# A change to a kernel

A Trainium2 kernel in Tile for eight cores. Each change is traced through the code before it is run; then its result is given, and at the end why.

## The inputs

From the reference program:

~~~python
kernel_name = 'mk_xattn_ffn_d2_seqx_r8_758b27'
~~~

The reference program's inputs, by name, type and shape, before any split over the cores:

~~~text
x: bfloat16 [32, 64, 512]
ctx_4096: bfloat16 [32, 64, 512]
L0_ffn_lora_A: bfloat16 [8, 16, 512]
L0_ffn_lora_B: bfloat16 [8, 512, 16]
L0_ffn_W: bfloat16 [512, 512]
L0_ffn_bias: bfloat16 [512]
L0_ffn_lora_weights: bfloat16 [8]
L1_xattn_Wq: bfloat16 [512, 512]
L1_xattn_bq: bfloat16 [512]
L1_xattn_Wk: bfloat16 [512, 128]
L1_xattn_bk: bfloat16 [128]
L1_xattn_Wv: bfloat16 [512, 128]
L1_xattn_bv: bfloat16 [128]
L1_xattn_Wo: bfloat16 [512, 512]
L1_xattn_bo: bfloat16 [512]
L1_ffn_gate_w: bfloat16 [512, 8]
L1_ffn_up_w: bfloat16 [512, 1024]
L1_ffn_down_w: bfloat16 [1024, 512]
L1_ffn_fc1_w: bfloat16 [512, 256]
L1_ffn_fc2_w: bfloat16 [256, 512]
L1_ffn_expert_w: bfloat16 [256, 256]
L1_ffn_ln_gamma: bfloat16 [512]
L1_ffn_ln_beta: bfloat16 [512]
~~~

## The kernel

This version passes the check below. Parts that the changes do not touch are left out, as marked.

~~~python
import numpy as np
import ml_dtypes
import concourse.bass as bass
import concourse.tile as tile
from concourse import mybir
from concourse.libnrt import PhysicalAddress
from concourse.replica_groups import get_dma_mask_from_physical, logical_to_physical_core_id
BF = mybir.dt.bfloat16
F32 = mybir.dt.float32
ACT = mybir.ActivationFunctionType
ALU = mybir.AluOpType
AX = mybir.AxisListType
def input_shard_spec():
    s = ("core_a", "core_b", "hbm")
    return {"x": (s, None, None), "ctx_4096": (s, None, None)}
def _consts():
    P = 128
    t = np.arange(64)
    c = {}
    c["ident"] = np.eye(P)
    re = np.cos(2 * np.pi * np.outer(t, np.arange(32)) / 64)
    im = -np.sin(2 * np.pi * np.outer(t, np.arange(32)) / 64)
# ... lines 23 to 35 left out
    IA = np.zeros((2, 2, 32, 2, 64))
    IB = np.zeros((2, 2, 32, 2, 64))
# ... lines 38 to 50 left out
    FW = np.zeros((2, 64, 2, 2, 64))
    FU = np.zeros((2, 64, 2, 2, 64))
    ure, uim = re.copy(), im.copy()
    ure[63] = -re[:63].sum(0)
    uim[63] = -im[:63].sum(0)
    for b in range(2):
        FW[b, :, b, 0], FW[b, :, b, 1] = re, im
        FU[b, :, b, 0], FU[b, :, b, 1] = ure, uim
    c["FU"] = FU.reshape(P, 256)
    c["FW"] = FW.reshape(P, 256)
    w = np.full(64, 2.0)
    w[0] = 1.0
    cs = (w[:, None] * np.cos(2 * np.pi * np.outer(f, t) / 128)) / 128
    sn = (w[:, None] * np.sin(2 * np.pi * np.outer(f, t) / 128)) / 128
    ny = ((-1.0) ** t) / 128
    IA = np.zeros((2, 64, 2, 2, 64))
    IB = np.zeros((2, 64, 2, 2, 64))
    for b in range(2):
# ... lines 69 to 73 left out
        IB[:, 0, b, b] = 0
    c["IA2"] = IA.reshape(P, 256)
    c["IB2"] = IB.reshape(P, 256)
    sel = np.zeros((2, 64, 2, 64))
    for b in range(2):
# ... lines 79 to 92 left out
    gi = np.zeros((P, 4, 128))
    for g in range(4):
        gi[g, g] = 1.0
    c["gind"] = gi.reshape(P, 512)
    c["ones"] = np.ones((P, 256))
    off, cols, o = {}, [], 0
    for k, v in c.items():
        off[k] = (o, o + v.shape[1])
        o += v.shape[1]
        cols.append(v)
    return np.concatenate(cols, 1).astype(ml_dtypes.bfloat16), off
HOP = 0.2
_PAR = (0.0, 0.25)
ENG = {
    "PE": mybir.EngineType.PE,
    "DVE": mybir.EngineType.DVE,
    "ACT": mybir.EngineType.Activation,
    "POOL": mybir.EngineType.Pool,
    "SP": mybir.EngineType.SP,
}
class Bank:
    def __init__(self):
        self.t = None
        self.uses = 0
class Plan:
    def __init__(self, banks):
        self.ops = []
        self.free = list(banks)
        self.wr = {}
        self.rd = {}
        self.ready = {}
        self.late = 0
    def op(self, eng, fn, r=(), w=(), lat=0.0, after=()):
        i = len(self.ops)
        deps = set(after)
        t0 = 0.0
        for k in r:
            if k in self.wr:
                deps.add(self.wr[k])
            t0 = max(t0, self.ready.get(k, 0.0))
        for k in w:
            if k in self.wr:
                deps.add(self.wr[k])
            deps.update(self.rd.get(k, ()))
        for k in w:
            self.wr[k] = i
            self.rd[k] = []
        for k in r:
            if k not in w:
                self.rd.setdefault(k, []).append(i)
        banks = []
        for k in list(r) + list(w):
            if isinstance(k, Bank) and k not in banks:
                banks.append(k)
                k.uses += 1
        self.ops.append(dict(eng=eng, fn=fn, deps=deps, t0=t0, banks=banks, lat=lat, late=self.late))
        return i
    def run(self, lag=0.0, quant=0.25):
        ops = self.ops
        n = len(ops)
        succ = [[] for _ in range(n)]
        for i, o in enumerate(ops):
            for d in o["deps"]:
                succ[d].append(i)
        tail = [0.0] * n
        for i in reversed(range(n)):
            c = min(ops[i]["eng"].values()) + ops[i]["lat"]
            tail[i] = c + max([HOP + tail[s] for s in succ[i]], default=0.0)
        for i in range(n):
            tail[i] -= lag * ops[i]["late"]
        left = [len(o["deps"]) for o in ops]
        ready = {i for i in range(n) if not left[i]}
        efree = {"POOL": 9.5, "ACT": 1.3, "PE": 0.0}
        est = [o["t0"] for o in ops]
        who = [None] * n
        end = [0.0] * n
        bfree = [(0.0, b) for b in self.free]
        log = []
        while ready:
            best = None
            for i in ready:
                o = ops[i]
                need = sum(1 for b in o["banks"] if b.t is None)
                if need > len(bfree):
                    continue
                tb = sorted(x[0] for x in bfree)[need - 1] + HOP if need else 0.0
                for e, c in o["eng"].items():
                    t = max(o["t0"], efree.get(e, 0.0), tb)
                    for d in o["deps"]:
                        t = max(t, end[d] + (HOP if who[d] != e or ops[d]["lat"] else (0.0 if e == "PE" else 0.13)))
                    key = (round(t / quant) if len(o["eng"]) == 1 else round((t + c - min(o["eng"].values())) / quant), -tail[i], t + c)
                    if best is None or key < best[0]:
                        best = (key, i, e, t, c)
            if best is None:
                raise RuntimeError("no op fits the free banks")
            _, i, e, t, c = best
            ready.discard(i)
            o = ops[i]
            for b in o["banks"]:
                if b.t is None:
                    bfree.sort(key=lambda x: x[0])
                    b.t = bfree.pop(0)[1]
            o["fn"](e)
            who[i], end[i] = e, t + c + o["lat"]
            efree[e] = t + c
            log.append((t, c, e, i))
            for b in o["banks"]:
                b.uses -= 1
                b.end = max(getattr(b, "end", 0.0), t + c)
                if b.uses == 0:
                    bfree.append((b.end, b.t))
            for s in succ[i]:
                left[s] -= 1
                if not left[s]:
                    ready.add(s)
        return log, max(end)
def kernel(tc, ins, outs):
    nc = tc.nc
# ... lines 211 to 213 left out
    NCOL = cdata.shape[1]
    SPL = coff["IA1"][0]
    SPL2 = coff["FW"][0]
    engs = {"PE": nc.tensor, "DVE": nc.vector, "ACT": nc.scalar, "POOL": nc.gpsimd, "SP": nc.sync}
    with (
        tc.sbuf_pool(name="wts", bufs=1) as wp,
        tc.sbuf_pool(name="act", bufs=1) as ap,
        tc.psum_pool(name="ps", bufs=1) as pp,
        tc.manual_schedule(engines=set(ENG.values())),
    ):
        nc.scalar.preload_act_table_set("natural_log_exp_and_others")
        res = [pp.tile([128, 512], F32, name=f"res{i}", tag=f"res{i}") for i in range(2)]
        P = Plan([pp.tile([128, 512], F32, name=f"bk{i}", tag=f"bk{i}") for i in range(6)])
        op = P.op
        uid = [0]
        def sb(shape, dt=BF, name="t"):
            uid[0] += 1
            return ap.tile(shape, dt, name=f"{name}{uid[0]}")
        def psb(b):
            return b.t[:].bitcast(BF)
        cst = wp.tile([128, NCOL], BF, name="cst")
        x_sb = ap.tile([128, 2, 512], BF, name="x_sb")
        c_sb = ap.tile([128, 2, 512], BF, name="c_sb")
        xv = ins["x"].rearrange("(i b) t d -> (b t) i d", i=2)
        cv = ins["ctx_4096"].rearrange("(i b) t d -> (b t) i d", i=2)
        rows = wp.tile([128, 1920], BF, name="rows")
        nc.vector.memset(rows[:], 0.0)
        eps = wp.tile([128, 1], F32, name="eps")
        nc.vector.memset(eps[:], 1e-5)
        nc.sync.dma_start(out=x_sb[:, 0, :], in_=xv[:, 0, :])
        nc.sync.dma_start(out=cst[:, 0:SPL], in_=cdram[:, 0:SPL])
        nc.sync.dma_start(out=c_sb[:], in_=cv)
        nc.sync.dma_start(out=x_sb[:, 1, :], in_=xv[:, 1, :])
        nc.sync.dma_start(out=cst[:, SPL:SPL2], in_=cdram[:, SPL:SPL2])
        nc.sync.dma_start(out=cst[:, SPL2:], in_=cdram[:, SPL2:])
        RT = P.ready
        RT.update(x0=2.3, c1=2.6, ctx=3.5, x1=3.9, c2=4.4, c3=5.8)
        def C(k):
            a, b = coff[k]
            return cst[:, a:b]
        def CB(k, b):
            a = coff[k][0] + b * 128
            return cst[:, a : a + 128]
        ident = C("ident")
        ones = C("ones")
        def load_w(name, kch, n, eng, t):
            tl = wp.tile([128, kch, n], BF, name="w_" + name)
            eng.dma_start(out=tl[:], in_=ins[name].rearrange("(k p) n -> p k n", p=128))
            RT[name] = t
            return tl
        la = wp.tile([128, 512], BF, name="la")
        lw8 = wp.tile([1, 8], BF, name="lw8")
        nc.gpsimd.dma_start(out=lw8[:], in_=ins["L0_ffn_lora_weights"].rearrange("(o n) -> o n", o=1))
        nc.gpsimd.dma_start(out=la[:], in_=ins["L0_ffn_lora_A"].rearrange("n r d -> (n r) d"))
        lb = wp.tile([128, 4, 8, 16], BF, name="lb")
        lbv = ins["L0_ffn_lora_B"].rearrange("n (k p) r -> p k n r", p=128)
        for k in range(4):
            nc.gpsimd.dma_start(out=lb[:, k], in_=lbv[:, k])
        RT.update(lw8=3.0, la=5.0, lb=10.0)
        def load_row(name, o, n):
            nc.gpsimd.dma_start(out=rows[0:1, o : o + n], in_=ins[name].rearrange("(o n) -> o n", o=1))
            RT[name] = 12.5
            return rows[:, o : o + n]
        b0 = load_row("L0_ffn_bias", 0, 512)
        bk = load_row("L1_xattn_bk", 1536, 128)
        bv = load_row("L1_xattn_bv", 1664, 128)
        bqg = rows[:, 1792:1920]
        nc.gpsimd.dma_start(
            out=rows[0:4, 1792:1920].rearrange("g (h d) -> g h d", h=8),
            in_=ins["L1_xattn_bq"].rearrange("(h g d) -> g h d", h=8, g=4),
# ... lines 284 to 291 left out
        wo = wp.tile([128, 4, 512], BF, name="wo")
        wov = ins["L1_xattn_Wo"].rearrange("(h g d) n -> g h d n", h=8, g=4)
        for g in range(4):
            nc.sync.dma_start(out=wo[:, g, :], in_=wov[g])
        RT["wo"] = 14.0
        gate = load_w("L1_ffn_gate_w", 4, 8, nc.gpsimd, 16.0)
        gam = wp.tile([128, 512], BF, name="gam")
        nc.gpsimd.dma_start(
            out=gam[:], in_=ins["L1_ffn_ln_gamma"].rearrange("(o n) -> o n", o=1).to_broadcast([128, 512])
        )
        RT["gam"] = 17.0
        def mm(o, l, r_, s, e, **kw):
            nc.tensor.matmul(o, lhsT=l, rhs=r_, start=s, stop=e, skip_group_check=True, **kw)
        def pec(n, k=1):
            return {"PE": k * (n / 1700.0 + 0.005)}
        def act(n):
            return 0.06 + n / 1200.0
        def evac(n, bf_src=False):
            return {"ACT": act(n), "DVE": 0.07 + n / (1920.0 if bf_src else 960.0) + 0.1}
        def copy(e, o, i_):
            if e == "ACT":
                nc.scalar.copy(out=o, in_=i_)
            else:
                nc.vector.tensor_copy(out=o, in_=i_)
        kf = sb([128, 2, 2, 512])
        uf = sb([128, 2, 2, 2, 512])
        for i in range(2):
            for j, nm in enumerate(("F1", "F1s")):
                p = Bank()
                op(pec(512), lambda e, p=p, nm=nm, i=i: mm(p.t[:], C(nm), c_sb[:, i, :], True, True), r=["ctx", "c1"], w=[p])
                op(evac(512), lambda e, p=p, i=i, j=j: copy(e, kf[:, i, j, :], p.t[:]), r=[p], w=[("kf", i, j)])
        for i in range(2):
            def fres(e, i=i):
                mm(res[i][:], ident, x_sb[:, i, :], True, False)
                mm(res[i][:], C("sel63"), c_sb[:, i, :], False, False)
            op(pec(512, 2), fres, r=[f"x{i}", "ctx", "c1", "c3"], w=[("res", i)])
        for i in range(2):
            for b in range(2):
                p = Bank()
                op(pec(512), lambda e, p=p, i=i, b=b: mm(p.t[:], CB("FU", b), c_sb[:, i, :], True, True), r=["ctx", "c2"], w=[p])
                op(evac(512), lambda e, p=p, i=i, b=b: copy(e, uf[:, 0, i, b, :], p.t[:]), r=[p], w=[("uf", i, b)])
        for hf in range(2):
            op(
                {"SP": 0.1},
                lambda e, hf=hf: nc.sync.dma_start(
                    out=uf[64 * hf : 64 * hf + 64, 1].rearrange("p i b n -> p (i b n)"),
                    in_=uf[64 - 64 * hf : 128 - 64 * hf, 0].rearrange("p i b n -> p (i b n)"),
                ),
                r=[("uf", i, b) for i in range(2) for b in range(2)],
                w=[("ufs", hf)],
                lat=2.5,
            )
        late = {}
        def loads(e):
            late["fc1"] = load_w("L1_ffn_fc1_w", 4, 256, nc.sync, 0)
            late["ew"] = load_w("L1_ffn_expert_w", 2, 256, nc.sync, 0)
            late["fc2"] = load_w("L1_ffn_fc2_w", 2, 512, nc.sync, 0)
            late["up"] = load_w("L1_ffn_up_w", 4, 1024, nc.sync, 0)
            late["down"] = load_w("L1_ffn_down_w", 8, 512, nc.sync, 0)
        op({"SP": 0.5}, loads, r=[("ufs", 0), ("ufs", 1)], w=["late"], lat=0.0)
        P.ready.update(fc1=16.5, ew=17.0, fc2=18.5, up=21.0, down=24.0)
        cf8 = sb([1, 8, 16])
        op(
            {"DVE": 0.1},
            lambda e: nc.vector.tensor_scalar(
                out=cf8[:],
                in0=lw8[:].rearrange("p (n o) -> p n o", o=1).to_broadcast([1, 8, 16]),
                scalar1=2.0,
                scalar2=None,
                op0=ALU.mult,
            ),
            r=["lw8"],
            w=["cf8"],
        )
        pcf = Bank()
        coef = sb([128, 1], F32)
        op(
            pec(64),
            lambda e: mm(pcf.t[:, 0:1], cf8[:].rearrange("p n r -> p (n r)"), ones[0:1, 0:1], True, True),
            r=["cf8", "c3"],
            w=[pcf],
        )
        op({"DVE": 0.1}, lambda e: nc.vector.tensor_copy(out=coef[:], in_=pcf.t[:, 0:1]), r=[pcf], w=["coef"])
        pbt = Bank()
        def lbtr(e):
            for k in range(4):
                nc.tensor.transpose(
                    psb(pbt)[:, k * 128 : (k + 1) * 128], lb[:, k].rearrange("p n r -> p (n r)"), ident
                )
        op(pec(128, 4), lbtr, r=["lb", "c1"], w=[pbt])
        lbt = sb([128, 512])
        op(
            {"ACT": act(512)},
            lambda e: nc.scalar.activation(out=lbt[:], in_=psb(pbt)[:, 0:512], func=ACT.Copy, scale=coef[:]),
            r=[pbt, "coef"],
            w=["lbt"],
        )
        weff = sb([128, 4, 512])
        for k in range(4):
            p = Bank()
            def fw(e, p=p, k=k):
                for o in range(4):
                    mm(p.t[:, o * 128 : (o + 1) * 128], w0[:, o, k * 128 : (k + 1) * 128], ident, o == 0, False)
            op(pec(128, 4), fw, r=["L0_ffn_W", "c1"], w=[p])
            op(
# ... lines 397 to 416 left out
            def ctr(e, p=p, i=i):
                for k in range(4):
                    nc.tensor.transpose(psb(p)[:, k * 128 : (k + 1) * 128], c_sb[:, i, k * 128 : (k + 1) * 128], ident)
# ... lines 420 to 429 left out
        op({"DVE": 0.07}, lambda e: nc.vector.tensor_copy(out=mh[:], in_=C("mh")), r=["c3"], w=["mh"])
        pk = Bank()
        def fk(e):
            mm(pk.t[:, 0:256], bk, ones[:, 0:256], True, False)
            for k in range(4):
                mm(pk.t[:, 0:256], wk[:, k, :], cT[:, k].rearrange("p i t -> p (i t)"), False, k == 3)
        op(pec(256, 5), fk, r=["L1_xattn_Wk", "L1_xattn_bk", ("cT", 0), ("cT", 1), "c3"], w=[pk])
        kbd = sb([128, 4, 2, 64])
        for h in range(2):
            def fkb(e, h=h):
                o = kbd[:, :, h, :]
                s = pk.t[:, 0:256].rearrange("p (b t) -> p b t", b=4)
                nc.scalar.activation(out=o, in_=s, func=ACT.Copy, scale=mh[:, h : h + 1])
            op({"ACT": act(256)}, fkb, r=[pk, "mh"], w=[("kbd", h)])
        pv_ = Bank()
        def fv(e):
            for b in range(4):
                mm(pv_.t[:, b * 128 : b * 128 + 128], ones[:, 0:128], bv, b == 0, False)
            for b in range(4):
                for k in range(4):
                    for hf in range(2):
                        mm(
                            pv_.t[64 * hf : 64 * hf + 64, b * 128 : b * 128 + 128],
                            cT[:, k, b // 2, (b % 2) * 64 : (b % 2) * 64 + 64],
                            wv[:, k, :],
                            False,
                            k == 3,
                        )
        op(pec(128, 20), fv, r=["L1_xattn_Wv", "L1_xattn_bv", ("cT", 0), ("cT", 1), "c3"], w=[pv_])
        vbd = sb([128, 16, 32])
        op(
            {"DVE": 0.65},
            lambda e: nc.vector.tensor_tensor(
                out=vbd[:],
                in0=pv_.t[:].rearrange("p (j c) -> p j c", j=16),
                in1=C("m2").rearrange("p (o c) -> p o c", o=1).to_broadcast([128, 16, 32]),
                op=ALU.mult,
            ),
            r=[pv_, "c3"],
            w=["vbd"],
        )
        ewT = sb([128, 2, 256])
        pe_ = Bank()
        def fe(e):
            for m in range(2):
                for l in range(2):
                    nc.tensor.transpose(
                        psb(pe_)[:, m * 256 + l * 128 : m * 256 + (l + 1) * 128],
                        late["ew"][:, l, m * 128 : (m + 1) * 128],
                        ident,
                    )
        op(pec(128, 4), fe, r=["late", "ew"], w=[pe_])
        op(
            evac(512, True),
            lambda e: copy(e, ewT[:].rearrange("p m l -> p (m l)"), psb(pe_)[:, 0:512]),
            r=[pe_],
            w=["ewT"],
        )
        G = sb([128, 2, 512])
        for l in range(2):
            p = Bank()
            def fg(e, p=p, l=l):
                for m in range(2):
                    mm(p.t[:], ewT[:, m, l * 128 : (l + 1) * 128], late["fc2"][:, m, :], m == 0, m == 1)
            op(pec(512, 2), fg, r=["ewT", "late", "fc2"], w=[p])
            op(evac(512), lambda e, p=p, l=l: copy(e, G[:, l, :], p.t[:]), r=[p], w=[("G", l)])
        def stats(i, tag, src, keys):
            st = sb([128, 6], F32)
            mv = sb([128, 2], F32)
            r1 = sb([128, 1], F32)
            r2 = sb([128, 1], F32)
            op({"DVE": 0.6}, lambda e: nc.vector.bn_stats(out=st[:], in_=src()), r=keys, w=[(tag, "st", i)])
            op({"DVE": 0.1}, lambda e: nc.vector.bn_aggr(out=mv[:], in_=st[:]), r=[(tag, "st", i)], w=[(tag, "mv", i)])
            op(
                {"ACT": 0.19},
                lambda e: nc.scalar.activation(out=r1[:], in_=mv[:, 1:2], func=ACT.Ln, bias=eps[:]),
                r=[(tag, "mv", i)],
                w=[(tag, "r1", i)],
            )
            op(
                {"ACT": 0.19},
                lambda e: nc.scalar.activation(out=r2[:], in_=r1[:], func=ACT.Exp, scale=-0.5),
                r=[(tag, "r1", i)],
                w=[(tag, "r", i)],
            )
            return mv, r2
        def ln(i, tag, src, keys, cost):
            mv, r = stats(i, tag, src, keys)
            h = sb([128, 512])
            op(
                {"DVE": cost},
                lambda e: nc.vector.tensor_scalar(
                    out=h[:], in0=src(), scalar1=mv[:, 0:1], scalar2=r[:], op0=ALU.subtract, op1=ALU.mult
                ),
                r=keys + [(tag, "mv", i), (tag, "r", i)],
                w=[(tag, "h", i)],
            )
            return h
        def transp(i, tag, h, key, after=None):
            p = Bank()
            hT = sb([128, 4, 128])
            def f(e):
                for k in range(4):
                    nc.tensor.transpose(psb(p)[:, k * 128 : (k + 1) * 128], h[:, k * 128 : (k + 1) * 128], ident)
            op(pec(128, 4), f, r=[key], w=[p])
            op(
                evac(512, True),
                lambda e: copy(e, hT[:], psb(p)[:, 0:512].rearrange("p (k t) -> p k t", k=4)),
                r=[p],
                w=[(tag, "T", i)],
            )
            return hT
        def brow(i, row, key):
            op(pec(512), lambda e: mm(res[i][:], ones[:, 0:128], row, False, False), r=[key, "c3"], w=[("res", i)])
        def bc(t, n=64):
            return t.rearrange("p (s o) -> p s o", o=1).to_broadcast([128, 8, n])
        mine = ap.tile([128, 2, 512], BF, name="mine")
        fin = []
        def l0_attn(i):
            q = ln(i, "q", lambda: x_sb[:, i, :], [f"x{i}"], 0.35)
            p = Bank()
            qf = sb([128, 512])
            prod = sb([128, 2, 512])
            op(pec(512), lambda e: mm(p.t[:], C("F1"), q[:], True, True), r=[("q", "h", i), "c1"], w=[p])
            op({"ACT": act(512)}, lambda e: nc.scalar.copy(out=qf[:], in_=p.t[:]), r=[p], w=[("qf", i)])
            op(
                {"DVE": 0.62},
                lambda e: nc.vector.tensor_tensor(
                    out=prod[:],
                    in0=qf[:].rearrange("p (o n) -> p o n", o=1).to_broadcast([128, 2, 512]),
                    in1=kf[:, i],
                    op=ALU.mult,
                ),
                r=[("qf", i), ("kf", i, 0), ("kf", i, 1)],
                w=[("prod", i)],
            )
            pc = Bank()
            def fc(e):
                for cc in range(4):
                    sl = slice(cc * 128, (cc + 1) * 128)
                    mm(pc.t[:, sl], prod[:, 0, sl], C("IA1"), True, False)
                    mm(pc.t[:, sl], prod[:, 1, sl], C("IB1"), False, True)
            op(pec(128, 8), fc, r=[("prod", i), "c2"], w=[pc])
            m8 = sb([128, 8, 8], F32)
            nm = sb([128, 8], F32)
            e8 = sb([128, 8, 8], F32)
            s8 = sb([128, 8], F32)
            bb = sb([128, 8], F32)
            M = sb([128, 8, 64])
            D = sb([128, 8, 64])
            Wn = sb([128, 512])
            def fmax(e):
                for s in range(8):
                    nc.vector.max(out=m8[:, s, :], in_=pc.t[:, s * 64 : (s + 1) * 64])
            op({"DVE": 1.05}, fmax, r=[pc], w=[("m8", i)])
            op(
                {"DVE": 0.08},
                lambda e: nc.vector.tensor_scalar(out=nm[:], in0=m8[:, :, 0], scalar1=-1.0, scalar2=None, op0=ALU.mult),
                r=[("m8", i)],
                w=[("nm", i)],
            )
            op(
                {"DVE": 0.135},
                lambda e: nc.vector.tensor_tensor(out=e8[:], in0=m8[:], in1=bc(nm[:], 8), op=ALU.add),
                r=[("m8", i), ("nm", i)],
                w=[("e8", i)],
            )
            op(
                {"ACT": 0.2},
                lambda e: nc.scalar.activation(out=e8[:], in_=e8[:], func=ACT.Exp),
                r=[("e8", i)],
                w=[("e8", i)],
            )
            v3 = lambda: pc.t[:].rearrange("p (s l) -> p s l", s=8)
            op(
                {"DVE": 0.62},
                lambda e: nc.vector.tensor_tensor(
                    out=M[:], in0=v3(), in1=m8[:, :, 7:8].to_broadcast([128, 8, 64]), op=ALU.is_ge
                ),
                r=[pc, ("m8", i)],
                w=[("M", i)],
            )
            op(
                {"DVE": 0.15},
                lambda e: nc.vector.tensor_reduce(out=s8[:], in_=e8[:], axis=AX.X, op=ALU.add),
                r=[("e8", i)],
                w=[("s8", i)],
            )
            op(
                {"ACT": 0.19},
                lambda e: nc.scalar.activation(out=s8[:], in_=s8[:], func=ACT.Ln),
                r=[("s8", i)],
                w=[("s8", i)],
            )
            op(
                {"DVE": 0.08},
                lambda e: nc.vector.tensor_tensor(out=bb[:], in0=nm[:], in1=s8[:], op=ALU.subtract),
                r=[("nm", i), ("s8", i)],
                w=[("bb", i)],
            )
            op(
                {"DVE": 0.62},
                lambda e: nc.vector.tensor_tensor(out=D[:], in0=v3(), in1=bc(bb[:]), op=ALU.add),
                r=[pc, ("bb", i)],
                w=[("D", i)],
            )
            op(
                {"ACT": act(512)},
                lambda e: nc.scalar.activation(out=D[:], in_=D[:], func=ACT.Exp),
                r=[("D", i)],
                w=[("D", i)],
            )
            op(
                {"DVE": 0.34},
                lambda e: nc.vector.tensor_tensor(
                    out=Wn[:], in0=D[:].rearrange("p s l -> p (s l)"), in1=M[:].rearrange("p s l -> p (s l)"), op=ALU.mult
                ),
                r=[("D", i), ("M", i)],
                w=[("Wn", i)],
            )
            wt = transp(i, "wt", Wn, ("Wn", i))
            for b in range(2):
                p2 = Bank()
                wf = sb([128, 512])
                pr = sb([128, 2, 512])
                op(
                    pec(512),
                    lambda e, p2=p2, b=b: mm(p2.t[:], CB("FW", b), wt[:].rearrange("p k t -> p (k t)"), True, True),
                    r=[("wt", "T", i), "c3"],
                    w=[p2],
                )
                op(
                    {"ACT": act(512)},
                    lambda e, p2=p2, wf=wf: nc.scalar.copy(out=wf[:], in_=p2.t[:]),
                    r=[p2],
                    w=[("wf", i, b)],
                )
                for j in range(2):
                    op(
                        {"DVE": 0.34},
                        lambda e, wf=wf, pr=pr, b=b, j=j: nc.vector.tensor_tensor(
                            out=pr[:, j], in0=wf[:], in1=uf[:, j, i, b, :], op=ALU.mult
                        ),
                        r=[("wf", i, b), ("uf", i, b)] + ([("ufs", 0), ("ufs", 1)] if j else []),
                        w=[("pr", i, b, j)],
                    )
                    op(
                        pec(512),
                        lambda e, pr=pr, b=b, j=j: mm(res[i][:], CB(("IA2", "IB2")[j], b), pr[:, j], False, False),
                        r=[("pr", i, b, j), "c3"],
                        w=[("res", i)],
                    )
        def l0_ffn(i):
            h = ln(i, "h1", lambda: res[i][:], [("res", i)], 0.72)
            hT = transp(i, "h1", h, ("h1", "h", i))
            brow(i, b0, "L0_ffn_bias")
            def f(e):
                for k in range(4):
                    mm(res[i][:], hT[:, k, :], weff[:, k, :], False, False)
            op(pec(512, 4), f, r=[("h1", "T", i)] + [("weff", k) for k in range(4)], w=[("res", i)])
        def l1_attn(i):
            h = ln(i, "h2", lambda: res[i][:], [("res", i)], 0.72)
            pq = Bank()
            op(
                pec(512),
                lambda e: mm(pq.t[:], bqg, C("gind"), True, False),
                r=["L1_xattn_bq", "c3", ("h2", "h", i)],
                w=[pq],
            )
            hT = transp(i, "h2", h, ("h2", "h", i))
            brow(i, bo, "L1_xattn_bo")
            def fq(e):
                for g in range(4):
                    for k in range(4):
                        mm(pq.t[:, g * 128 : (g + 1) * 128], wqp[:, k, g, :], hT[:, k, :], False, k == 3)
            op(pec(128, 16), fq, r=[("h2", "T", i), pq] + [("wqp", k) for k in range(4)], w=[pq])
            QT = sb([128, 2, 4, 64])
            op(
                {"ACT": act(512)},
                lambda e: nc.scalar.activation(
                    out=QT[:].rearrange("p b g t -> p g b t"),
                    in_=pq.t[:].rearrange("p (g b t) -> p g b t", g=4, b=2),
                    func=ACT.Copy,
                    scale=0.25,
                ),
                r=[pq],
                w=[("QT", i)],
            )
            mx = sb([128, 4, 128])
            op({"POOL": 0.5}, lambda e: nc.gpsimd.memset(mx[:], 0.0), w=[("mx", i, j) for j in range(4)])
            for jp in range(2):
                S = [Bank(), Bank()]
                def fs(e, S=S, jp=jp):
                    for b in range(2):
                        for gp in range(2):
                            c = b * 2 + gp
                            for j2 in range(2):
                                j = 2 * jp + j2
                                rs = slice(32 * j, 32 * j + 32)
                                mm(
                                    S[j2].t[:, c * 128 : (c + 1) * 128],
                                    QT[rs, b, 2 * gp : 2 * gp + 2, :].rearrange("p g t -> p (g t)"),
                                    kbd[rs, 2 * i + b].rearrange("p h t -> p (h t)"),
                                    True,
                                    True,
                                    tile_position=(32 * j, 0),
                                )
                op({"PE": 0.45}, fs, r=[("QT", i), ("kbd", 0), ("kbd", 1)], w=S)
                for j2 in range(2):
                    j = 2 * jp + j2
                    op(
                        {"DVE": 0.6},
                        lambda e, j=j, j2=j2, S=S: nc.vector.tensor_reduce(
                            out=mx[:, :, 32 * j : 32 * j + 2],
                            in_=S[j2].t[:].rearrange("p (c h t) -> p c h t", c=4, h=2),
# ... lines 745 to 751 left out
            def fm(e):
                for c in range(4):
                    nc.tensor.transpose(psb(pm)[:, c * 128 : (c + 1) * 128], mx[:, c, :], ident)
# ... lines 755 to 757 left out
            PT = sb([128, 4, 512])
            for jp in range(2):
                T = [Bank(), Bank()]
# ... lines 761 to 826 left out
            def fo(e):
                for g in range(4):
                    mm(res[i][:], yT[:, g, :], wo[:, g, :], False, False)
            op(pec(512, 4), fo, r=[("yT", i), "wo"], w=[("res", i)])
        def l1_ffn(i):
# ... lines 832 to 836 left out
            for c2 in range(2):
                p = Bank()
                pu.append(p)
                def fu(e, p=p, c2=c2):
                    for c in range(4):
                        for k in range(4):
                            n = (c2 * 4 + c) * 128
                            mm(p.t[:, c * 128 : (c + 1) * 128], late["up"][:, k, n : n + 128], hT[:, k, :], k == 0, k == 3)
# ... lines 845 to 847 left out
                    def fg(e):
                        for k in range(4):
                            mm(pg.t[:, 0:8], hT[:, k, :], gate[:, k, :], k == 0, k == 3)
# ... lines 851 to 869 left out
            def frw(e):
                nc.vector.max(out=t8[:], in_=pg.t[:, 0:8])
                nc.vector.tensor_tensor(out=rw[:], in0=t8[:, 0:1], in1=t8[:, 1:2], op=ALU.add)
                nc.vector.tensor_scalar(out=dg[:], in0=ident, scalar1=rw[:], scalar2=None, op0=ALU.mult)
# ... lines 874 to 876 left out
            def fh(e):
                for k in range(4):
                    mm(ph.t[:, k * 128 : (k + 1) * 128], h[:, k * 128 : (k + 1) * 128], dg[:], True, True)
# ... lines 880 to 887 left out
            def fl(e):
                for l in range(2):
                    for k in range(4):
                        mm(
                            pl.t[:, l * 128 : (l + 1) * 128],
                            late["fc1"][:, k, l * 128 : (l + 1) * 128],
                            hrT[:, k, :],
                            k == 0,
                            k == 3,
                        )
# ... lines 898 to 904 left out
            )
            pv = Bank()
            for c2 in range(2):
                def fdn(e, c2=c2):
                    for k in range(4 * c2, 4 * c2 + 4):
                        mm(pv.t[:], uT[:, k, :], late["down"][:, k, :], k == 0, False)
                op(pec(512, 4), fdn, r=[("uT", i, c2), "late", "down"] + ([pv] if c2 else []), w=[pv])
            def fgg(e):
                for l in range(2):
                    mm(pv.t[:], xl[:, l, :], G[:, l, :], False, l == 1)
            op(pec(512, 2), fgg, r=[("xl", i), ("G", 0), ("G", 1), pv], w=[pv])
            mv, r = stats(i, "o", lambda: pv.t[:], [pv])
            t1 = sb([128, 512], F32)
            op(
                {"DVE": 0.72},
                lambda e: nc.vector.scalar_tensor_tensor(
                    out=t1[:], in0=pv.t[:], scalar=mv[:, 0:1], in1=gam[:], op0=ALU.subtract, op1=ALU.mult
                ),
                r=[pv, ("o", "mv", i), "gam"],
                w=[("t1", i)],
            )
            op(
                {"DVE": 0.66},
                lambda e: nc.vector.scalar_tensor_tensor(
                    out=mine[:, i, :], in0=t1[:], scalar=r[:], in1=res[i][:], op0=ALU.mult, op1=ALU.add
                ),
                r=[("t1", i), ("o", "r", i), ("res", i)],
                w=[("mine", i)],
            )
        for st in (l0_attn, l0_ffn, l1_attn, l1_ffn):
# ... lines 935 to 937 left out
        P.late = 0
        every = [ap.tile([128, 7, 512], BF, name=f"every{i}") for i in range(2)]
        ov = out.rearrange("(r i b) t d -> (b t) r i d", r=8, i=2)
        def gather(e):
            with tc.collective(
                replica_groups=[list(range(8))], shared_outs=[every[0][:], every[1][:]], sems=2
            ) as cc:
                for arm in tc.SwitchCoreId([ENG["POOL"], ENG["SP"]], n=128):
                    rank = arm.logical % 8
                    base = arm.logical - rank
                    phys = [logical_to_physical_core_id(base + r, arm.node_id_4) for r in range(8)]
                    mask = [get_dma_mask_from_physical(phys[r], phys[0]) for r in range(8)]
                    if rank:
                        pa = PhysicalAddress.from_phys(phys[0], node_id=arm.node_id_4)
                        for i in range(2):
                            cc.remote_dma(
                                every[i][:, rank - 1, :],
                                mine[:, i, :],
                                remote_sem=cc.sems[i],
                                pid=pa.pnc,
                                routing_id=pa.rid,
                                dma_engine_mask=mask[rank],
                            )
                    else:
                        cc.wait_entry_barrier(synchronizes=[every[0][:], every[1][:]])
                        inc = sum(bin(m).count("1") for m in mask[1:])
                        for i in range(2):
                            cc.wait_inc(cc.sems[i], inc, acquire=[every[i][:]])
                            nc.sync.dma_start(out=ov[:, 0, i, :], in_=mine[:, i, :])
                            nc.sync.dma_start(out=ov[:, 1:8, i, :], in_=every[i][:])
        op({"POOL": 3.0}, gather, r=[("mine", 0), ("mine", 1)], w=["gath"])
        log, span = P.run(*_PAR)
        _report(log, span)
def _report(log, span):
    pass
~~~

## The check

Each version is built for the chip and then run in the instruction-level simulator with its race detector on. The run must end, and the outputs must be finite and agree with the reference within bounds. A version can fail by a data race, a semaphore race, a deadlock, NaN or inf, wrong values, a read of memory that it has not written, or a refusal by the build. The simulator fills memory that was never written with NaN and refuses most reads of bytes that still belong to an earlier tile. Tile gives a tile its slot at its first write; tiles of one tag take their slots in the order in which the code first writes them, while other ready work may be reordered; a deadlock over slots is found when the kernel is built.

## Change 1, to the kernel above

~~~diff
--- before.py
+++ after.py
@@ -102,7 +102,7 @@
         cols.append(v)
     return np.concatenate(cols, 1).astype(ml_dtypes.bfloat16), off
 HOP = 0.2
-_PAR = (0.0, 0.25)
+_PAR = (3, 0.5, 0.7)
 ENG = {
     "PE": mybir.EngineType.PE,
     "DVE": mybir.EngineType.DVE,
@@ -122,6 +122,7 @@
         self.rd = {}
         self.ready = {}
         self.late = 0
+        self.fills = 0
     def op(self, eng, fn, r=(), w=(), lat=0.0, after=()):
         i = len(self.ops)
         deps = set(after)
@@ -147,7 +148,7 @@
                 k.uses += 1
         self.ops.append(dict(eng=eng, fn=fn, deps=deps, t0=t0, banks=banks, lat=lat, late=self.late))
         return i
-    def run(self, lag=0.0, quant=0.25):
+    def run(self, lag, quant, fill, filler):
         ops = self.ops
         n = len(ops)
         succ = [[] for _ in range(n)]
@@ -162,7 +163,7 @@
             tail[i] -= lag * ops[i]["late"]
         left = [len(o["deps"]) for o in ops]
         ready = {i for i in range(n) if not left[i]}
-        efree = {"POOL": 9.5, "ACT": 1.3, "PE": 0.0}
+        efree = {"POOL": 9.5, "ACT": 1.3, "PE": 1.2}
         est = [o["t0"] for o in ops]
         who = [None] * n
         end = [0.0] * n
@@ -192,6 +193,13 @@
                 if b.t is None:
                     bfree.sort(key=lambda x: x[0])
                     b.t = bfree.pop(0)[1]
+            gap = t - efree.get(e, 0.0)
+            if e == "PE" and gap > 0.5 and fill:
+                idle = [x for x in bfree if x[0] <= efree[e]]
+                k = int((gap * fill - 0.1) / 0.27)
+                if idle and k > 0:
+                    filler(min(idle, key=lambda x: x[0])[1], k)
+                    self.fills += k
             o["fn"](e)
             who[i], end[i] = e, t + c + o["lat"]
             efree[e] = t + c
@@ -238,8 +246,8 @@
         cv = ins["ctx_4096"].rearrange("(i b) t d -> (b t) i d", i=2)
         rows = wp.tile([128, 1920], BF, name="rows")
         nc.vector.memset(rows[:], 0.0)
-        eps = wp.tile([128, 1], F32, name="eps")
-        nc.vector.memset(eps[:], 1e-5)
+        zz = wp.tile([128, 512], BF, name="zz")
+        nc.vector.memset(zz[:], 0.0)
         nc.sync.dma_start(out=x_sb[:, 0, :], in_=xv[:, 0, :])
         nc.sync.dma_start(out=cst[:, 0:SPL], in_=cdram[:, 0:SPL])
         nc.sync.dma_start(out=c_sb[:], in_=cv)
@@ -303,7 +311,7 @@
         def mm(o, l, r_, s, e, **kw):
             nc.tensor.matmul(o, lhsT=l, rhs=r_, start=s, stop=e, skip_group_check=True, **kw)
         def pec(n, k=1):
-            return {"PE": k * (n / 1700.0 + 0.005)}
+            return {"PE": k * (n / 1900.0 + 0.005)}
         def act(n):
             return 0.06 + n / 1200.0
         def evac(n, bf_src=False):
@@ -326,10 +334,14 @@
                 mm(res[i][:], C("sel63"), c_sb[:, i, :], False, False)
             op(pec(512, 2), fres, r=[f"x{i}", "ctx", "c1", "c3"], w=[("res", i)])
         for i in range(2):
+            pb = [Bank(), Bank()]
+            def fu_(e, pb=pb, i=i):
+                for b in range(2):
+                    rs = slice(64 * b, 64 * b + 64)
+                    mm(pb[b].t[:], CB("FU", b)[rs, :], c_sb[rs, i, :], True, True, tile_position=(64 * b, 0))
+            op({"PE": 0.5}, fu_, r=["ctx", "c2"], w=pb)
             for b in range(2):
-                p = Bank()
-                op(pec(512), lambda e, p=p, i=i, b=b: mm(p.t[:], CB("FU", b), c_sb[:, i, :], True, True), r=["ctx", "c2"], w=[p])
-                op(evac(512), lambda e, p=p, i=i, b=b: copy(e, uf[:, 0, i, b, :], p.t[:]), r=[p], w=[("uf", i, b)])
+                op(evac(512), lambda e, p=pb[b], i=i, b=b: copy(e, uf[:, 0, i, b, :], p.t[:]), r=[pb[b]], w=[("uf", i, b)])
         for hf in range(2):
             op(
                 {"SP": 0.1},
@@ -496,20 +508,15 @@
         def stats(i, tag, src, keys):
             st = sb([128, 6], F32)
             mv = sb([128, 2], F32)
-            r1 = sb([128, 1], F32)
             r2 = sb([128, 1], F32)
             op({"DVE": 0.6}, lambda e: nc.vector.bn_stats(out=st[:], in_=src()), r=keys, w=[(tag, "st", i)])
             op({"DVE": 0.1}, lambda e: nc.vector.bn_aggr(out=mv[:], in_=st[:]), r=[(tag, "st", i)], w=[(tag, "mv", i)])
             op(
-                {"ACT": 0.19},
-                lambda e: nc.scalar.activation(out=r1[:], in_=mv[:, 1:2], func=ACT.Ln, bias=eps[:]),
+                {"POOL": 0.12},
+                lambda e: nc.gpsimd.tensor_scalar(
+                    out=r2[:], in0=mv[:, 1:2], scalar1=1e-5, scalar2=-0.5, op0=ALU.add, op1=ALU.pow
+                ),
                 r=[(tag, "mv", i)],
-                w=[(tag, "r1", i)],
-            )
-            op(
-                {"ACT": 0.19},
-                lambda e: nc.scalar.activation(out=r2[:], in_=r1[:], func=ACT.Exp, scale=-0.5),
-                r=[(tag, "r1", i)],
                 w=[(tag, "r", i)],
             )
             return mv, r2
@@ -571,7 +578,6 @@
                     mm(pc.t[:, sl], prod[:, 1, sl], C("IB1"), False, True)
             op(pec(128, 8), fc, r=[("prod", i), "c2"], w=[pc])
             m8 = sb([128, 8, 8], F32)
-            nm = sb([128, 8], F32)
             e8 = sb([128, 8, 8], F32)
             s8 = sb([128, 8], F32)
             bb = sb([128, 8], F32)
@@ -583,15 +589,11 @@
                     nc.vector.max(out=m8[:, s, :], in_=pc.t[:, s * 64 : (s + 1) * 64])
             op({"DVE": 1.05}, fmax, r=[pc], w=[("m8", i)])
             op(
-                {"DVE": 0.08},
-                lambda e: nc.vector.tensor_scalar(out=nm[:], in0=m8[:, :, 0], scalar1=-1.0, scalar2=None, op0=ALU.mult),
+                {"DVE": 0.135},
+                lambda e: nc.vector.tensor_tensor(
+                    out=e8[:], in0=m8[:], in1=m8[:, :, 0:1].to_broadcast([128, 8, 8]), op=ALU.subtract
+                ),
                 r=[("m8", i)],
-                w=[("nm", i)],
-            )
-            op(
-                {"DVE": 0.135},
-                lambda e: nc.vector.tensor_tensor(out=e8[:], in0=m8[:], in1=bc(nm[:], 8), op=ALU.add),
-                r=[("m8", i), ("nm", i)],
                 w=[("e8", i)],
             )
             op(
@@ -623,13 +625,13 @@
             )
             op(
                 {"DVE": 0.08},
-                lambda e: nc.vector.tensor_tensor(out=bb[:], in0=nm[:], in1=s8[:], op=ALU.subtract),
-                r=[("nm", i), ("s8", i)],
+                lambda e: nc.vector.tensor_tensor(out=bb[:], in0=m8[:, :, 0], in1=s8[:], op=ALU.add),
+                r=[("m8", i), ("s8", i)],
                 w=[("bb", i)],
             )
             op(
                 {"DVE": 0.62},
-                lambda e: nc.vector.tensor_tensor(out=D[:], in0=v3(), in1=bc(bb[:]), op=ALU.add),
+                lambda e: nc.vector.tensor_tensor(out=D[:], in0=v3(), in1=bc(bb[:]), op=ALU.subtract),
                 r=[pc, ("bb", i)],
                 w=[("D", i)],
             )
@@ -648,37 +650,42 @@
                 w=[("Wn", i)],
             )
             wt = transp(i, "wt", Wn, ("Wn", i))
+            p2 = [Bank(), Bank()]
+            wf = sb([128, 2, 512])
+            pr = sb([128, 2, 2, 512])
+            def fwf(e):
+                for b in range(2):
+                    rs = slice(64 * b, 64 * b + 64)
+                    mm(
+                        p2[b].t[:],
+                        CB("FW", b)[rs, :],
+                        wt[rs].rearrange("p k t -> p (k t)"),
+                        True,
+                        True,
+                        tile_position=(64 * b, 0),
+                    )
+            op({"PE": 0.5}, fwf, r=[("wt", "T", i), "c3"], w=p2)
             for b in range(2):
-                p2 = Bank()
-                wf = sb([128, 512])
-                pr = sb([128, 2, 512])
+                op(evac(512), lambda e, b=b: copy(e, wf[:, b], p2[b].t[:]), r=[p2[b]], w=[("wf", i, b)])
+            for j in range(2):
                 op(
-                    pec(512),
-                    lambda e, p2=p2, b=b: mm(p2.t[:], CB("FW", b), wt[:].rearrange("p k t -> p (k t)"), True, True),
-                    r=[("wt", "T", i), "c3"],
-                    w=[p2],
+                    {"DVE": 0.6},
+                    lambda e, j=j: nc.vector.tensor_tensor(out=pr[:, j], in0=wf[:], in1=uf[:, j, i], op=ALU.mult),
+                    r=[("wf", i, 0), ("wf", i, 1), ("uf", i, 0), ("uf", i, 1)] + ([("ufs", 0), ("ufs", 1)] if j else []),
+                    w=[("pr", i, j)],
                 )
-                op(
-                    {"ACT": act(512)},
-                    lambda e, p2=p2, wf=wf: nc.scalar.copy(out=wf[:], in_=p2.t[:]),
-                    r=[p2],
-                    w=[("wf", i, b)],
-                )
-                for j in range(2):
-                    op(
-                        {"DVE": 0.34},
-                        lambda e, wf=wf, pr=pr, b=b, j=j: nc.vector.tensor_tensor(
-                            out=pr[:, j], in0=wf[:], in1=uf[:, j, i, b, :], op=ALU.mult
-                        ),
-                        r=[("wf", i, b), ("uf", i, b)] + ([("ufs", 0), ("ufs", 1)] if j else []),
-                        w=[("pr", i, b, j)],
-                    )
-                    op(
-                        pec(512),
-                        lambda e, pr=pr, b=b, j=j: mm(res[i][:], CB(("IA2", "IB2")[j], b), pr[:, j], False, False),
-                        r=[("pr", i, b, j), "c3"],
-                        w=[("res", i)],
-                    )
+                def fia(e, j=j):
+                    for b in range(2):
+                        os = slice(64 * b, 64 * b + 64)
+                        mm(
+                            res[i][os, :],
+                            CB(("IA2", "IB2")[j], b)[:, os],
+                            pr[:, j, b],
+                            False,
+                            False,
+                            tile_position=(0, 64 * b),
+                        )
+                op({"PE": 0.5}, fia, r=[("pr", i, j), "c3"], w=[("res", i)])
         def l0_ffn(i):
             h = ln(i, "h1", lambda: res[i][:], [("res", i)], 0.72)
             hT = transp(i, "h1", h, ("h1", "h", i))
@@ -965,8 +972,16 @@
                             cc.wait_inc(cc.sems[i], inc, acquire=[every[i][:]])
                             nc.sync.dma_start(out=ov[:, 0, i, :], in_=mine[:, i, :])
                             nc.sync.dma_start(out=ov[:, 1:8, i, :], in_=every[i][:])
-        op({"POOL": 3.0}, gather, r=[("mine", 0), ("mine", 1)], w=["gath"])
-        log, span = P.run(*_PAR)
+        for i in range(2):
+            op({"POOL": 0.1}, lambda e: None, r=[("mine", i)], w=[("arr", i)], lat=1.8)
+            op({"OUT": 2.9}, lambda e: None, r=[("arr", i)], w=[("out", i)])
+        def filler(bank, n):
+            for _ in range(n):
+                mm(bank[:], zz[:, 0:128], zz[:], True, True)
+        tt_ = sb([128, 512]); tu_ = sb([128, 8], F32); tv_ = sb([128,512]);
+        nc.gpsimd.tensor_scalar(out=tv_[:], in0=zz[:], scalar1=2.0, scalar2=1.0, op0=ALU.mult, op1=ALU.add)
+        log, span = P.run(*_PAR, filler)
         _report(log, span)
+        gather(None)
 def _report(log, span):
     pass
~~~

### Trace

1. Inventory, in the diff's order.
 - `_PAR`, `run` signature, `self.fills`: three tuning numbers plus a callback; the PE start estimate becomes 1.2.
 - Filler hook in `run`: extra matmuls into one idle bank of `bk0..bk5`.
 - `eps` removed; `zz` [128,512] BF added, zeroed on VectorE.
 - `pec`: cost estimate only.
 - `fu_`: two K=64 matmuls at row tiles 0 and 64, into two banks.
 - `stats`: Ln and Exp on ScalarE become one `gpsimd.tensor_scalar` add/pow; `r1` goes.
 - Softmax: `nm` removed, signs changed in `e8`, `bb`, `D`.
 - Inverse part of `l0_attn`: `fwf` row tiles, wide `wf`/`pr`, `fia` column tiles into `res[i]`.
 - Tail: dummy ops, `filler`, tiles `tt_`, `tu_`, `tv_`, one Pool `tensor_scalar`; `gather(None)` after `run`.

2. Call shape. `P.run(*_PAR, filler)` binds lag=3, quant=0.5, fill=0.7, filler: four arguments for four parameters. `"OUT"` is no key of `efree`, but `efree.get(e, 0.0)` supplies 0.0 and `efree[e] = t + c` sets it. The hook's `efree[e]` is reached only with `e == "PE"`, which is present. `idle` holds (time, tile) pairs, so `bank[:]` indexes a PSUM tile. These close.

3. Can filler overwrite a live bank? The op's own banks are popped before `idle = [x for x in bfree if x[0] <= efree[e]]`. A bank enters `bfree` only under `b.uses == 0`, when its last user's `fn` has already been emitted. Example: `kf` matmul and its copy give uses 2; after the copy is emitted the bank returns. A later filler write is therefore traced after that copy, and Tile makes the PE wait for the reader. The model's times play no part in that. `res0` and `res1` are not in the list, so no accumulator is hit.

4. Does filler leave bad bits? It issues start=True on a bank with no open group: `pq`, `pv` and `pv_` keep uses above zero while accumulating. The next owner of the bank starts with True (`o == 0` in `fw`, `b == 0` in `fv`, `k == 0` in `fdn`) or with transposes, which overwrite. `fv` starts per bank only at b=0: that clears the bank's bits, and b=1..3 overwrite their own columns. The Trainium skill on PSUM says exactly that: first_mm clears the whole bank over written quadrants. Zeros left by filler vanish.

5. Filler followed by a row-tiled write in one bank. Could `fu_`, `fwf` or `fs` take the bank a filler just wrote? Yes, with no reader between. The Trainium skill on PSUM warns about two different row tiles in one bank. Filler has K=128 and occupies every row group, so a matmul at row 64 shares rows with it rather than running beside it on disjoint rows; the TensorE page states that matmuls start and complete in program order. This is not a pair of disjoint row tiles. A conservative detector remains a small doubt.

6. `fu_` by hand. b=0: `CB("FU",0)[0:64]`, `c_sb[0:64, i]`, position (0,0), bank pb[0]. b=1: rows 64:128, position (64,0), bank pb[1]. Operands start at the same partition as the row tile, and the banks differ, so the row-tile collision cannot occur here. Values: `FU[b, :, b, 0], FU[b, :, b, 1] = ure, uim` puts nonzeros of column block b only in rows of b; dropping the other 64 rows removes zero products. The same holds for `FW` in `fwf`, with `wt[rs]` giving [64, 512] on the right partitions.

7. `fia`. Output `res[i][64b:64b+64]`, lhsT `CB(..., b)[:, os]` is [128,64], position (0, 64b): column tile equals output start partition. Two column tiles in one bank on different partitions are allowed by AWS's guide as quoted in the PSUM page. Are the dropped columns zero? The `IA`/`IB` fill is partly left out (in `_consts`); the printed `IB[:, 0, b, b] = 0` fits a block indexed b,b, and columns of block b are then `os`. start=False adds, since `fres` set the bits on all four quadrants and 512 columns. Dependency: `fia` reads `("pr", i, j)` and writes `("res", i)`, chained after `fres`.

8. Shapes of `pr`. `uf` is [128, 2, 2, 2, 512], so `uf[:, j, i]` is [128,2,512], equal to `wf[:]` and `pr[:, j]`. Before the multiply, both `wf` halves are written by the two `evac` ops, and j=1 adds both `ufs` keys. Closures: `b=b`, `j=j` are defaults; `p2`, `wf`, `pr`, `i` are per call. No late binding.

9. Softmax signs. Before: e8 = m8 - max; bb = -max - ln s; D = v + bb. Now bb = max + ln s, D = v - bb. Identical. `m8[:, :, 0]` is [128,8], step 8, F32 like `s8`. No printed use of `nm` remains in `l0_attn`.

10. `stats`. r = (var + 1e-5)^-0.5 replaces exp(-0.5 ln(var+eps)); equal. Both operands are SBUF F32 [128,1], so the ban on PSUM for GpSimd is respected. The builder's acceptance of pow there is not stated by the Trainium skill. Variance is nonnegative, so the base is positive and no NaN appears. The Pool write to VectorE scalar read is a traced dependency.

11. Removed `eps`: its only printed reader was the deleted Ln. Some of `l1_attn` and `l1_ffn` is left out; no guess.

12. Bank shortage: can "no op fits the free banks" occur? `fu_` and `fwf` need two at once out of six and release them at plain copies. `S` and `T` already take pairs. Evacuations need no further bank, so the pairs drain. The exact order depends on left-out lines.

13. Tail. `gather(None)` follows `run`, so both `mine` writes are already traced; formerly its op key forced the same. The cores still share the unchanged semaphores and counts. The `tv_` instruction reads `zz` after its VectorE memset; nobody reads `tv_`. `tt_` and `tu_` are never touched, so never take a slot and are never read. Space grows by about 3 KiB per partition.

14. Weighing. No certain failure was met. The riskiest new access is filler writing a recycled bank, closed by `if b.uses == 0` before `bfree.append` together with Tile's traced ordering. Residual doubts are the Pool pow, the greedy bank order and row tiles after filler. A pass is expected.

Verdict before the run: it passes the check (chance of passing: 79 in 100).

### Result

The version was refused by the build.

~~~text
AssertionError: tensor_scalar on nc.gpsimd: op0=add and op1=pow must each be one of bypass, add, subtract, mult, max, min, is_equal, is_gt, is_ge, is_le, is_lt, the Pool engine's TENSOR_SCALAR op set (neuron-cc: NCC_IXCG966 "Instruction engine check failed (Pool)"; a bit-vector op pair is a Vector-engine-only form there, NCC_IBIR766). not_equal and the bit-vector ops run on nc.vector.tensor_scalar; divide, pow, mod and abs_max on neither engine's tensor_scalar
~~~

## Trying a fix

The message refuses a `tensor_scalar` on `nc.gpsimd` with `op0=add` and `op1=pow`. That is the call which change 1 put into `stats`: `scalar1=1e-5, scalar2=-0.5, op0=ALU.add, op1=ALU.pow`. The add is in the listed Pool set and pow is not; the message says that pow runs on neither engine's `tensor_scalar`, so a move to VectorE would fail too. The other printed Pool `tensor_scalar`, into `tv_`, uses mult and add, both listed. A repair has to supply (var + 1e-5)^-0.5 by legal instructions and still write the key `(tag, "r", i)`. ScalarE's Ln with bias `eps`, then Exp with scale -0.5, gives it from the table set that the kernel preloads. This needs the tiles `r1` and `eps` again. All other parts of the change stay.

~~~diff
--- before.py
+++ after.py
@@ -249,4 +249,6 @@
         zz = wp.tile([128, 512], BF, name="zz")
         nc.vector.memset(zz[:], 0.0)
+        eps = wp.tile([128, 1], F32, name="eps")
+        nc.vector.memset(eps[:], 1e-5)
         nc.sync.dma_start(out=x_sb[:, 0, :], in_=xv[:, 0, :])
         nc.sync.dma_start(out=cst[:, 0:SPL], in_=cdram[:, 0:SPL])
@@ -509,13 +511,18 @@
             st = sb([128, 6], F32)
             mv = sb([128, 2], F32)
+            r1 = sb([128, 1], F32)
             r2 = sb([128, 1], F32)
             op({"DVE": 0.6}, lambda e: nc.vector.bn_stats(out=st[:], in_=src()), r=keys, w=[(tag, "st", i)])
             op({"DVE": 0.1}, lambda e: nc.vector.bn_aggr(out=mv[:], in_=st[:]), r=[(tag, "st", i)], w=[(tag, "mv", i)])
             op(
-                {"POOL": 0.12},
-                lambda e: nc.gpsimd.tensor_scalar(
-                    out=r2[:], in0=mv[:, 1:2], scalar1=1e-5, scalar2=-0.5, op0=ALU.add, op1=ALU.pow
-                ),
+                {"ACT": 0.19},
+                lambda e: nc.scalar.activation(out=r1[:], in_=mv[:, 1:2], func=ACT.Ln, bias=eps[:]),
                 r=[(tag, "mv", i)],
+                w=[(tag, "r1", i)],
+            )
+            op(
+                {"ACT": 0.19},
+                lambda e: nc.scalar.activation(out=r2[:], in_=r1[:], func=ACT.Exp, scale=-0.5),
+                r=[(tag, "r1", i)],
                 w=[(tag, "r", i)],
             )
~~~

No pow is left in the printed code, and the Ln and Exp pair is the one that passed before. `eps` and `r1` add a few bytes per partition. The planner gets a longer ScalarE chain, so its order of ops and bank choices can shift. The build stopped at the refusal, so a second fault may lie behind it: filler followed by row-tiled matmuls in one bank, the column tiles of `fia`, the unwritten `tt_` and `tu_`, or a bank shortage. Each looks sound from the printed lines, so a pass is likelier than not. Chance of passing: 77 in 100.

The patched version passed the check.

The run confirms that the refused `pow` was what stopped the build and that nothing in the patched version fails the check; the patched version was not run on a chip. Its ops in `stats` have other engines and costs, so `run` may choose another order and other filler places than it would have for change 1 as written. The patch cures the fault for the check. It gives up one part of the change, the move of Ln and Exp off ScalarE, and keeps the filler, the row and column tiles and the softmax signs. No other printed place needs mending.

## Why change 1 failed

The rule comes from the message: both operations of a Pool `tensor_scalar` must be in the set that the builder lists for that engine. It looks at operations, not at operands, dependencies or schedule, so the first emission of the op in `stats` fails whatever order `run` chooses. Before the change `stats` put no arithmetic on Pool: the value came from two ScalarE activations.

On a chip. The build refuses this version, so no program exists and nothing reaches a chip.

The trace in hindsight. Step 10 went wrong. It stood on the deciding line and wrote "The builder's acceptance of pow there is not stated by the Trainium skill", then moved on to sign and dependency, and step 14 filed "the Pool pow" among residual doubts while it named the filler as the riskiest part. An operation that nothing printed supports on that engine was treated as acceptable by default.

The printed code gave a reason for more weight. None of the printed `ALU` uses before the change is `pow`, and the only printed compute on `nc.gpsimd` was a `memset`. The change thus brought a new operation and a new engine for arithmetic in one instruction. Pool's exact set was not printed before the message, but the open question should have lowered the estimate well below 79.

Step 13 passed the other Pool `tensor_scalar` without checking its operations; they are legal. Nothing turned on its figure of about 3 KiB per partition. The other doubts, the greedy bank order and row tiles after filler, did not show as faults when the patched version ran.

To carry over. When a change moves arithmetic to another engine, check each `op0` and `op1` against the set the builder allows for that instruction on that engine; by the message, `tensor_scalar` takes no `pow` on Pool or on VectorE.
